# A change to a kernel

A Trainium2 kernel in Tile. Each change is traced through the code before it is run; then its result is given, and at the end why.

## The inputs

The reference program's inputs, by name, type and shape:

~~~text
x: float32 [12500, 128]
src: int32 [212500]
dst: int32 [212500]
edge_weight: float32 [212500]
L0_gnn_W1: float32 [128, 64]
L0_gnn_a_src1: float32 [64]
L0_gnn_a_dst1: float32 [64]
L0_gnn_b1: float32 [64]
L0_gnn_W2: float32 [64, 128]
L0_gnn_a_src2: float32 [128]
L0_gnn_a_dst2: float32 [128]
L0_gnn_b2: float32 [128]
L1_gnn_Wq: float32 [128, 128]
L1_gnn_bq: float32 [128]
L1_gnn_Wk: float32 [128, 128]
L1_gnn_bk: float32 [128]
L1_gnn_Wv: float32 [128, 128]
L1_gnn_bv: float32 [128]
L1_gnn_Wskip: float32 [128, 128]
L1_gnn_bskip: float32 [128]
L1_gnn_Wo: float32 [128, 128]
L1_gnn_bo: float32 [128]
L1_gnn_g1: float32 [128]
L1_gnn_b1: float32 [128]
L1_gnn_Wf1: float32 [128, 512]
L1_gnn_bf1: float32 [512]
L1_gnn_Wf2: float32 [512, 128]
L1_gnn_bf2: float32 [128]
L1_gnn_g2: float32 [128]
L1_gnn_b2: float32 [128]
L2_gnn_Wm: float32 [257, 128]
L2_gnn_bm: float32 [128]
L2_gnn_W1: float32 [256, 128]
L2_gnn_b1: float32 [128]
L2_gnn_W2: float32 [128, 128]
L2_gnn_b2: float32 [128]
~~~

## The kernel

This version passes the check below. Parts that the changes do not touch are left out, as marked.

~~~python
from contextlib import ExitStack
import concourse.bass as bass
import concourse.tile as tile
from concourse import mybir
from concourse.bass import ds
from concourse.masks import make_identity
from concourse._compat import with_exitstack
F32 = mybir.dt.float32
I32 = mybir.dt.int32
BF16 = mybir.dt.bfloat16
F8 = mybir.dt.float8e4
AF = mybir.ActivationFunctionType
ALU = mybir.AluOpType
AX = mybir.AxisListType
SPQ = mybir.EngineType.SP
ACTQ = mybir.EngineType.Activation
N = 12500
E = 212500
P = 128
T = (N + P - 1) // P
NP = T * P
LAST = N - (T - 1) * P
D = 128
HID = 64
H = 8
HD = D // H
FF = 512
CH = (E + P - 1) // P
U = 17
GS = 3
NG = (U + GS - 1) // GS
WB, WF = 3, 3
VW = U + WB + WF
EW = VW * P
RC = (CH + P - 1) // P
CP = RC * P
assert U * T >= CH
K = 16
SP_ = 125
SF = E // SP_
W = 340
# ... lines 42 to 47 stand in the diff
FAR = 255.0
LN_EPS = 1e-5
SM_EPS = 1e-16
@with_exitstack
def gnn_kernel(ctx, tc, a, out):
    nc = tc.nc
    V, S, GP, PE, SY = nc.vector, nc.scalar, nc.gpsimd, nc.tensor, nc.sync
    PSUM = bass.MemoryType.PSUM
    dram = ctx.enter_context(tc.tile_pool(name="dram", bufs=1, space=bass.MemoryType.DRAM))
    const = ctx.enter_context(tc.tile_pool(name="const", bufs=1))
    psp = tc.tile_pool(name="ps", bufs=2, space=PSUM)
    ps_now = psp.__enter__(), {"mm": 2, "b": 2, "t": 2, "h": 2}
    src_e = dram.tile([EP, 1], F32, name="src_e")
    ew_e = dram.tile([EP, 1], F32, name="ew_e")
    dst_e = dram.tile([EP, 1], F32, name="dst_e")
    firsts_d = dram.tile([NB, 1], F32, name="firsts_d")
    list_d = dram.tile([T, 1], I32, name="list_d")
    gen_d = dram.tile([NP, XW], F32, name="gen_d")
    nf_d = dram.tile([5, P], BF16, name="nf_d")
    ww_d = dram.tile([3, D], BF16, name="ww_d")
    feat_d = dram.tile([T, 5, EW], BF16, name="feat_d")
    last_d = dram.tile([T, 5, EW], BF16, name="last_d")
    ewf_d = dram.tile([3, CP * P], BF16, name="ewf_d")
    first_d = dram.tile([1, (CP + 16) * P], BF16, name="first_d")
    xd = dram.tile([NP, D], F32, name="xd")
    x2d = dram.tile([NP, 2 * D], F32, name="x2d")
    st_d = dram.tile([T, P, VW * P], F8, name="st_d")
    se_d = dram.tile([T, P, VW * P], F8, name="se_d")
    t1 = dram.tile([NP, HID + 2], F32, name="t1")
# ... lines 77 to 81 left out
    ident = const.tile([P, P], F32, name="ident")
    make_identity(nc, ident)
    ones = const.tile([P, P], F32, name="ones")
    V.memset(ones, 1.0)
    eps = const.tile([P, 1], F32, name="eps")
    V.memset(eps, LN_EPS)
    jslot_i = const.tile([P, K], I32, name="jslot_i")
    GP.iota(jslot_i, pattern=[[1, K]], base=0, channel_multiplier=0)
    jslot = const.tile([P, K], F32, name="jslot")
    V.tensor_copy(jslot, jslot_i)
    nid_i = const.tile([P, T], I32, name="nid_i")
    GP.iota(nid_i, pattern=[[P, T]], base=0, channel_multiplier=1)
    nid = const.tile([P, T], F32, name="nid")
    V.tensor_copy(nid, nid_i)
    AD = const.tile([P, T], F32, name="AD")
    MX = const.tile([P, T], F32, name="MX")
    RS = const.tile([P, T], F32, name="RS")
    NM = const.tile([P, T], F32, name="NM")
    IDX = const.tile([P, CP], I32, name="IDX")
    FIRST = const.tile([P, CP], BF16, name="FIRST")
    ADX = const.tile([P, T, 3, 2], BF16, name="ADX")
    FLAG = const.tile([P, T], I32, name="FLAG")
    LIST = const.tile([1, T], I32, name="LIST")
    NOV = const.tile([1, 1], I32, name="NOV")
    NCH = const.tile([1, T], I32, name="NCH")
    ROWG = const.tile([P, T], F32, name="ROWG")
    DEGG = const.tile([P, T], F32, name="DEGG")
    def psum(shape, tag, name):
        pool, banks = ps_now
# ... lines 111 to 117 stand in the diff
    def line(ap):
        return ap.rearrange("(o n) -> o n", o=1)
    def col(name):
        return load(name, [P, 1], a[name].rearrange("(p o) -> p o", o=1))
    def row(name):
        n = a[name].shape[0]
        return load(name, [P, n], a[name].partition_broadcast(P))
    w1x = const.tile([P, HID + 2], F32, name="w1x")
    w2x = const.tile([HID, D + 2], F32, name="w2x")
    avs = {}
    for wx, cols, n in ((w1x, HID, "1"), (w2x, D, "2")):
        S.dma_start(wx[:, :cols], a["L0_gnn_W" + n])
        avs[n] = const.tile([cols, 2], F32, name="av" + n)
# ... lines 131 to 213 stand in the diff
            b = pool.tile(shape, BF16, name=f"{name}b{i}")
            S.copy(b, x)
            parts.append(b)
            if i < 2:
                V.tensor_tensor(x, x, b, ALU.subtract)
        return parts
    def square(pool, x, shape, name):
        i = x
        V.tensor_tensor(i, x, x, ALU.mult)
        yield
        hi = pool.tile(shape, BF16, name=name + "hi")
        S.copy(hi, i)
        yield
        lo = pool.tile(shape, BF16, name=name + "lo")
        V.tensor_tensor(lo, i, hi, ALU.subtract)
        yield
        return hi, lo
    blocks = dst_e[0:E, :].rearrange("(b w) o -> b (w o)", w=W)
    def lower(pool, first, target, n, name):
        j1 = pool.tile([n, NB], F32, name=name + "j1")
        nblk = pool.tile([n, 1], F32, name=name + "nb")
        V.tensor_scalar(j1, first[:n, :], target, None, op0=ALU.is_lt, op1=ALU.add,
                        accum_out=nblk)
        blk = pool.tile([n, 1], F32, name=name + "bk")
        V.tensor_scalar(blk, nblk, -1.0, 0.0, op0=ALU.add, op1=ALU.max)
        blk_i = pool.tile([n, 1], I32, name=name + "bi")
        V.tensor_copy(blk_i, blk)
        db = pool.tile([n, W], F32, name=name + "db")
        GP.indirect_dma_start(out=db, out_offset=None, in_=blocks,
                              in_offset=bass.IndirectOffsetOnAxis(ap=blk_i[:, 0:1], axis=0))
        j2 = pool.tile([n, W], F32, name=name + "j2")
        within = pool.tile([n, 1], F32, name=name + "wi")
        V.tensor_scalar(j2, db, target, None, op0=ALU.is_lt, op1=ALU.add, accum_out=within)
        r = pool.tile([n, 1], F32, name=name + "rw")
        V.scalar_tensor_tensor(r, blk, float(W), within, op0=ALU.mult, op1=ALU.add)
        return r
    NF = const.tile([5, P], BF16, name="NF")
    WW = const.tile([9, D], BF16, name="WW")
    B3 = const.tile([3, 5 * D], BF16, name="B3")
    ones3 = const.tile([3, P], BF16, name="ones3")
    V.memset(ones3, 1.0)
    def chunks(out, x, on):
        o = out.rearrange("p (r b) -> p r b", b=RC)
        for b0 in range(0, RC, 4):
            n = min(4, RC - b0)
            px = psum([P, 4, P], "b", "px")
            for b in range(n):
                PE.transpose(px[:, b, :], x[:, (b0 + b) * P:(b0 + b + 1) * P], ident)
            yield
            on(o[:, :, b0:b0 + n].rearrange("p r b -> p b r"), px[:, :n, :])
    def small_rows(rp):
        ni_ = rp.tile([1, P], I32, name="ni_")
        GP.iota(ni_, pattern=[[1, P]], base=0, channel_multiplier=0)
        n_ = rp.tile([1, P], F32, name="n_")
        V.tensor_copy(n_, ni_)
        m2 = rp.tile([1, P], BF16, name="m2")
        V.tensor_scalar_mul(m2, n_, -2.0)
        hi, lo = yield from square(rp, n_, [1, P], "n2")
        o1 = rp.tile([1, P], BF16, name="o1")
        V.memset(o1, 1.0)
# ... lines 274 to 279 stand in the diff
            SY.dma_start(WW[3 * i:3 * i + 3, :],
# ... lines 281 to 325 stand in the diff
        V.tensor_scalar_mul(tn1, tn, -1.0)
        tn2 = wp.tile([P, 1], F32, name="tn2")
# ... lines 328 to 344 stand in the diff
        yield
        flag = wp.tile([1, T], F32, name="flag")
        V.tensor_copy(flag, p2[:1, :T])
        zr = wp.tile([1, T], F32, name="zr")
        V.memset(zr, 0.0)
        ord_ = wp.tile([1, T], F32, name="ord_")
        V.tensor_tensor_scan(ord_, flag, zr, 0.0, op0=ALU.add, op1=ALU.add)
        V.tensor_copy(NOV, ord_[:, T - 1:T])
        at = wp.tile([1, T], F32, name="at")
        V.scalar_tensor_tensor(at, flag, -float(2 * T), ord_, op0=ALU.mult, op1=ALU.add)
        V.tensor_scalar_add(at, at, float(2 * T - 1))
        yield
        pfl = psum([P, P], "mm", "pfl")
        PE.matmul(pfl[:, :T], ones[0:1, :], flag, start=True, stop=True)
        p3 = psum([P, P], "mm", "p3")
        PE.transpose(p3[:T, 0:1], at, ident[0:1, 0:1])
        yield
        V.tensor_copy(FLAG, pfl[:, :T])
        at_i = wp.tile([T, 1], I32, name="at_i")
        V.tensor_copy(at_i, p3[:T, 0:1])
        GP.indirect_dma_start(out=list_d, in_=tid, in_offset=None,
                              out_offset=bass.IndirectOffsetOnAxis(ap=at_i[:, 0:1], axis=0),
                              bounds_check=T - 1, oob_is_err=False)
        SY.dma_start(LIST, list_d.rearrange("(p t) c -> p (t c)", p=1))
        yield
        yield from chunks(IDX, sd, V.tensor_copy)
        ch = wp.tile([P, RC * P], F32, name="ch")
        V.tensor_tensor(ch, dd[:, 1:], dd[:, :RC * P], ALU.not_equal)
        yield
        yield from chunks(FIRST, ch, S.copy)
        m = wp.tile([P, RC * P], BF16, name="m")
        S.mul(m, ch, -BIG)
        SY.dma_start(first_d[0, P:(CP + 1) * P].rearrange("(p f) -> p f", p=P), m)
        yield
        dl = w
        V.tensor_scalar(dl, w, tn1[:T, :], FAR, op0=ALU.add, op1=ALU.min)
        V.tensor_scalar_max(dl, dl, -1.0)
        yield
        xb = wp.tile([T, EW], BF16, name="xb")
        S.copy(xb, dl)
        SY.dma_start(feat_d[:, 2, :], xb)
        hi, lo = yield from square(wp, dl, [T, EW], "q")
# ... lines 387 to 395 stand in the diff
        st = dp.tile([P, GT, V.BN_STATS_DIM], F32, name="st")
        for j in range(GT):
            V.bn_stats(st[:, j, :], x[:, j, :])
        yield
        mv = dp.tile([P, GT, V.BN_AGGR_DIM], F32, name="mv")
        for j in range(GT):
            V.bn_aggr(mv[:, j, :], st[:, j, :])
        yield
        rs = RS[:, at]
# ... lines 405 to 407 left out
        V.scalar_tensor_tensor(NM[:, at], mv[:, :, 0], -1.0, rs, op0=ALU.mult, op1=ALU.mult)
        yield
        pm = psum([P, 512], "h", "pm")[:, :GT * (HID + 2)].rearrange("p (t c) -> p t c", t=GT)
        for j0, n in ((0, 4), (4, GT - 4)):
            h = dp.tile([P, 4, D], F32, name="h")
            for j in range(n):
                t = t0 + j0 + j
# ... lines 415 to 417 left out
            pt = psum([P, 4, P], "t", "pt")
            for j in range(n):
                PE.transpose(pt[:, j, :], h[:, j, :], ident)
            yield
            hT = dp.tile([P, 4, P], F32, name="hT")
            (V.tensor_copy if j0 else S.copy)(hT[:, :n, :], pt[:, :n, :])
            yield
            for j in range(n):
                PE.matmul(pm[:, j0 + j, :], hT[:, j, :], w1x, start=True, stop=True)
            yield
        r = dp.tile([P, GT, HID + 2], F32, name="r")
        V.memset(r[:, :, HID:HID + 1], 1.0)
        S.copy(r[:, :, :HID], pm[:, :, :HID])
        V.tensor_copy(AM[:, at, :], pm[:, :, HID:])
        yield
        V.tensor_copy(r[:, :, HID + 1:], AM[:, at, 0:1])
        SY.dma_start(t1[t0 * P:(t0 + GT) * P, :].rearrange("(t p) c -> p t c", p=P), r)
        yield
    def logits_of_loops(dp):
        V.tensor_copy(AD, AM[:, :, 1])
        e0 = dp.tile([P, T], F32, name="e0")
        V.tensor_add(e0, AM[:, :, 0], AD)
        V.scalar_tensor_tensor(MX, e0, 0.2, e0, op0=ALU.mult, op1=ALU.max)
        am = dp.tile([P, T, 2], F32, name="am")
        V.tensor_copy(am[:, :, 0], AD)
        V.tensor_copy(am[:, :, 1], MX)
        for i in range(3):
# ... lines 445 to 523 stand in the diff
        st = w_([P, V.BN_STATS_DIM], "st")
        V.bn_stats(st, src)
        mv = w_([P, V.BN_AGGR_DIM], "mv")
        V.bn_aggr(mv, st)
        yield
        S.activation(rs, mv[:, 1:2], AF.Sqrt, bias=eps)
        yield
        V.reciprocal(rs, rs)
        V.tensor_scalar(nm, mv[:, 0:1], rs, -1.0, op0=ALU.mult, op1=ALU.mult)
# ... lines 533 to 535 left out
        S.activation(h, x, AF.Relu, bias=NM[:, t:t + 1], scale=RS[:, t:t + 1])
        return h
    def pre(t, x):
        yield from norm(x, RS[:, t:t + 1], NM[:, t:t + 1])
# ... lines 540 to 542 left out
    def features(src, t, c=D):
        x = w_([P, c], "x", 4)
        if src is not a["x"] or t < T - 1:
            SY.dma_start(x, src[rows(t), :])
# ... lines 547 to 550 left out
    def transposed(src, cols=D):
        pt = psum([P, 512], "mm", "pt")
# ... lines 553 to 569 left out
    def gat_begin(t, hT, wx, c, table):
        pm = psum([P, 512], "mm", "pm")
        PE.matmul(pm[:, :c + 2], hT, wx, start=True, stop=True)
        yield
        r = w_([P, D + 2], "gr")
        S.copy(r[:, :c], pm[:, :c])
# ... lines 576 to 586 left out
        V.tensor_copy(ADX[:, t, 0, :], am)
        V.tensor_tensor(rest, am, ADX[:, t, 0, :], ALU.subtract)
        V.tensor_copy(ADX[:, t, 1, :], rest)
        V.tensor_tensor(ADX[:, t, 2, :], rest, ADX[:, t, 1, :], ALU.subtract)
    def gat_end(r, c, bias):
        z = w_([P, 1], "z")
        V.tensor_scalar_add(z, r[:, c:c + 1], SM_EPS)
        V.reciprocal(z, z)
# ... lines 595 to 601 stand in the diff
        yield
        oT = yield from transposed(o, HID)
        yield from gat_begin(t, oT, w2x, D, t2)
    def after_gat2(t, r, x):
        o = gat_end(r, D, b02)
        xx = w_([P, 2 * D], "xx")
        V.tensor_add(xx[:, :D], x, o)
        V.tensor_add(xx[:, D:], xx[:, :D], bn2)
        SY.dma_start(x2d[rows(t), :], xx)
        yield
        hT = yield from transposed((yield from pre(t, xx[:, :D])))
        pm = psum([P, 512], "mm", "pm")
        PE.matmul(pm[:, :3 * D], hT, wqkv, start=True, stop=False)
        PE.matmul(pm[:, :3 * D], ones3, B3[:, :3 * D], start=False, stop=True)
        yield
        q3 = work.tile([P, 3 * D], BF16, name="q3_")
        q, rest = pm[:, :D], w_([P, D], "rest")
        S.copy(q3[:, :D], q)
        r = w_([P, D + XW], "kv")
        S.copy(r[:, :D], pm[:, D:2 * D])
        v = r[:, D:].rearrange("p (h d) -> p h d", h=H)
        S.copy(v[:, :, :HD], pm[:, 2 * D:3 * D].rearrange("p (h d) -> p h d", h=H))
        V.memset(v[:, :, HD:], 1.0)
# ... lines 625 to 632 left out
    def after_attn(t, r, x):
# ... lines 634 to 642 left out
        pt = psum([P, 512], "mm", "pt")
# ... lines 644 to 657 left out
        S.activation(y, po, AF.Identity, bias=nm, scale=rs)
        yield
        pt = psum([P, 512], "mm", "pt")
# ... lines 661 to 665 left out
        pf = psum([P, FF // P, P], "mm", "pf")
# ... lines 667 to 674 left out
        PE.matmul(p2, yT, ident, start=True, stop=False)
# ... lines 676 to 682 left out
        S.activation(u, p2, AF.Identity, bias=nm2, scale=rs2)
# ... lines 684 to 740 left out
    def listed(table, c, begin, chunk, wid, ew=False, dt=F32):
        with tc.tile_pool(name="loop", bufs=1) as lp, tc.tile_pool(name="edge", bufs=1) as ed:
# ... lines 743 to 749 left out
            at = lp.tile([P, 1], F32, name="l_at")
# ... lines 751 to 755 left out
            n_over = nc.values_load(NOV[0:1, 0:1], min_val=0, max_val=T)
# ... lines 757 to 794 left out
    def gat_listed(table, c):
        def begin(t, st):
            h, m, s, acc, ad, res = (st[k] for k in ("h", "m", "s", "acc", "ad", "res"))
            SY.dma_start(h[:, :c + 2], table[ds(t * P, P), :])
            V.tensor_copy(ad, AD[:, ds(t, 1)])
            V.tensor_copy(acc[:, :c], h[:, :c])
            V.memset(s[:, 0:1], 1.0)
            V.tensor_copy(m[:, 0:1], MX[:, ds(t, 1)])
            def end():
                V.tensor_copy(res[:, :c], acc[:, :c])
                V.tensor_copy(res[:, c:c + 1], s[:, 0:1])
            return end
        def chunk(g, mk, ng, st):
            m, s, acc, ad, ed = (st["m"][:, 0:1], st["s"][:, 0:1], st["acc"][:, :c], st["ad"],
                                 st["ed"])
            e = ed.tile([P, K], F32, name="e")
            V.tensor_scalar(e, g[:, :, c + 1], ad, None, op0=ALU.add)
            V.scalar_tensor_tensor(e, e, 0.2, e, op0=ALU.mult, op1=ALU.max)
            V.tensor_add(e, e, ng)
            cm = ed.tile([P, 1], F32, name="cm")
            V.reduce_max(cm, e, AX.X)
            nm = ed.tile([P, 1], F32, name="nm")
            V.tensor_scalar(nm, cm, m, -1.0, op0=ALU.max, op1=ALU.mult)
            corr = ed.tile([P, 1], F32, name="corr")
            S.activation(corr, m, AF.Exp, bias=nm)
            ex = ed.tile([P, K], F32, name="ex")
            S.activation(ex, e, AF.Exp, bias=nm)
            V.tensor_scalar_mul(m, nm, -1.0)
            cs = ed.tile([P, 1], F32, name="cs")
            p = ed.tile([P, K], F32, name="p")
            V.scalar_tensor_tensor(p, ex, 1.0, mk, op0=ALU.mult, op1=ALU.mult, accum_out=cs)
            V.scalar_tensor_tensor(s, s, corr, cs, op0=ALU.mult, op1=ALU.add)
            h = g[:, :, :c]
            V.tensor_mul(h, h, p.unsqueeze(2).to_broadcast([P, K, c]))
            red = ed.tile([P, D], F32, name="red")
            V.reduce_sum(red[:, :c], over_slots(h), AX.X)
            V.scalar_tensor_tensor(acc, acc, corr, red[:, :c], op0=ALU.mult, op1=ALU.add)
        listed(table, c + 2, begin, chunk, c + 1)
# ... lines 833 to 877 left out
    def max_chunk(g, mk, ng, st):
        acc, ew, ed = st["acc"][:, :D], st["ew"], st["ed"]
# ... lines 880 to 912 left out
    RG = 4
    RU = RG * NG
    def last_rows(pool):
        tn_i = pool.tile([T, 1], I32, name="tn_i", bufs=1)
# ... lines 917 to 923 left out
        for c0 in range(0, EW, n):
            n = min(n, EW - c0)
            rd_ = pool.tile([T, 4 * P + 1], F32, name="lrd")
# ... lines 927 to 957 left out
        feats, bufs = feat_d, 18
# ... lines 959 to 965 left out
        def load(self, u):
            yield
# ... lines 968 to 1053 left out
    def edge_pass(name, table, wid, dt, wids, work_of, post, extra=()):
        nonlocal ps_now
        w = work_of
        with tc.tile_pool(name=name, bufs=2) as pool, \
                tc.tile_pool(name="ps_" + name, bufs=1, space=PSUM) as pp, tc.manual_schedule():
            ps_now, w.pool, w.table, w.wid, w.dt, w.wids = (pp, w.banks), pool, table, wid, dt, wids
            cal = {}
            def at(r, rank, g):
                cal.setdefault(r, []).append((rank, g))
            for u in range(T):
                r0 = u * RU
                at(r0 - RU, 0, w.load(u))
                at(r0 + RU - 4, 0, w.load2(u))
                for i, _ in enumerate(groups_of(u)):
                    at(r0 - RU + i * RG, 0, w.gather(u, i))
                    at(r0 + i * RG, 5, w.e1(u, i))
                    if w.e2_at is not None:
                        at(r0 + w.e2_at[i], 4, w.e2(u, i))
                if w.chain_at is not None:
                    at(r0 + w.chain_at, 3, w.chain(u))
                n = len(w.batches(u))
                rt = r0 + w.tile_at
                at(rt - RU, 0, w.tile_load(u))
                at(rt, 0, w.x_load(u))
                for b in range(n):
                    at(rt + RU - 9 - 3 * (n - 1 - b), 2, w.batch(u, b, n))
                at(rt + RU - 4, 1, w.ends(u, post))
            for g in extra:
                at(0, 1, g(pool))
            live, r = [], min(cal)
            while live or cal:
                live += cal.pop(r, [])
                live.sort(key=lambda g: g[0])
                live = [g for g in live if next(g[1], live) is not live]
                r += 1
# ... lines 1089 to 1096 left out
    def spread(u, f, sts, c, n, each):
# ... lines 1098 to 1100 left out
        lo = max(c, U - WB)
# ... lines 1102 to 1105 left out
        for i in range(len(todo) + lag):
            if i >= lag:
                t, c0, at, m = todo[i - lag]
# ... lines 1109 to 1111 left out
            if lag and 1 <= i <= len(todo):
                _, _, at, m = todo[i - 1]
# ... lines 1114 to 1143 left out
    def node_max(pool, lg, n0, k, h, pb):
# ... lines 1145 to 1171 left out
        pb = pb[:, :k * r].rearrange("p (s r) -> p s r", s=k)
# ... lines 1173 to 1184 left out
    class gat(Pass):
# ... lines 1186 to 1193 left out
        def load(self, u):
            if self.made:
                self.f[u] = None
                self.st[u] = self.node_hots(u)
            else:
                self.f[u] = nodes_of(self.pool, u)
            yield
# ... lines 1201 to 1230 left out
        def chain(self, u):
# ... lines 1232 to 1237 left out
            pb = yield from node_max(pool, lg, self.n0[u], 1, 1, ps_)
# ... lines 1239 to 1250 left out
            lo = self.lo[u] = pool.tile([P, U, 2], F32, name="lo")
# ... lines 1252 to 1290 left out
    class attn(Pass):
        bufs, source, width = 17, x2d, 2 * D
# ... lines 1293 to 1298 left out
        def load(self, u):
            self.st[u] = self.node_hots(u)
            for t in (u, u + 1):
                if t < T and t not in self.q:
                    self.q[t] = self.pool.tile([P, 3 * D], BF16, name="q", bufs=5)
                    SY.dma_start(self.q[t], tq[rows(t), :])
            yield
# ... lines 1306 to 1326 left out
        def chain(self, u):
# ... lines 1328 to 1332 left out
            pb = yield from node_max(pool, lg, self.n0[u], 3, H, ps_)
# ... lines 1334 to 1353 left out
    class maximum(Pass):
        feats, bufs, source, made = last_d, 20, xd, False
# ... lines 1356 to 1360 left out
        def load(self, u):
            pool = self.pool
            e0, n = u * U * P, chunks_of(u) * P
            w = self.w[u] = pool.tile([9, U * P], BF16, name="w", bufs=3)
            for i in range(3):
                SY.dma_start(w[3 * i:3 * i + 3, :n], ewf_d[:, e0:e0 + n])
            n0 = self.n0[u] = pool.tile([P, U * P], BF16, name="n0", bufs=3)
            SY.dma_start(n0[:, :n], first_d[0, P + e0:P + e0 + n].partition_broadcast(P))
            yield
        def e1(self, u, i):
            pool = self.pool
            c0, m = groups_of(u)[i]
            cols = slice(c0 * P, (c0 + m) * P)
# ... lines 1374 to 1381 left out
            V.tensor_tensor_scan(fm[:, :m, :].rearrange("p j e -> p (j e)"), self.n0[u][:, cols],
                                 pg, self.prev, op0=ALU.add, op1=ALU.max)
            self.prev = fm[:, m - 1, P - 1:P]
            yield
            pt = by4("x", "pt_f")
            for j in range(m):
                PE.transpose(pt[:, j, :], fm[:, j, :], ident)
            yield
            ft = pool.tile([P, GS, D + 1], F32, name="xf", bufs=12)
            V.memset(ft[:, :, D:], 1.0)
            S.copy(ft[:, :m, :D], pt[:, :m, :])
# ... lines 1393 to 1395 left out
        def result(self, t, acc):
            r = yield from self.summed(acc, D + 1)
            self.listed_too(t, r)
            return r
    class total(maximum):
        bufs, made = 24, True
        tile_at = 10
        banks = {"acc": 2, "mm": 2}
        def load(self, u):
            yield
        def e1(self, u, i):
            c0, m = groups_of(u)[i]
# ... lines 1408 to 1415 stand in the diff
    edge_pass("attn", tkv, D + XW, F32, XW, attn(), after_attn)
    with tc.tile_pool(name="wwp", bufs=1) as wp:
        ww = wp.tile([P, D], F32, name="ww")
        SY.dma_start(ww, a["L2_gnn_Wm"][2 * D, :].partition_broadcast(P))
        def with_ww(g, mk, ng, st):
            st["ww"] = ww
            max_chunk(g, mk, ng, st)
        plain_listed(ts_, D, -BIG, True, with_ww)
    edge_pass("max", ts_, D, F32, D + 1, maximum(), after_max)
    plain_listed(th, D + 1, 0.0, False, sum_chunk)
    edge_pass("sum", th, D + 1, F32, D + 1, total(), after_sum)
def sort_edges(tc, a, dram, psum, ident, tri, src_e, ew_e, dst_e):
    nc = tc.nc
    V, S, G, PE, SY = nc.vector, nc.scalar, nc.gpsimd, nc.tensor, nc.sync
    B = SP_
    cnt_d = dram.tile([NP, 1], F32, name="cnt_d")
    start_d = dram.tile([NP, 1], F32, name="start_d")
    rank_d = dram.tile([E, 1], F32, name="rank_d")
    def at(ix):
        return bass.IndirectOffsetOnAxis(ap=ix[:, 0:1], axis=0)
    def col(ap, e, n):
        return ap[ds(e, n)].rearrange("(p o) -> p o", o=1)
    with tc.tile_pool(name="sort", bufs=1) as sp:
        low = sp.tile([B, B], F32, name="low")
        V.memset(low, 1.0)
        G.affine_select(out=low, in_=low, compare_op=ALU.is_gt, fill=0.0, base=0,
                        pattern=[[-1, B]], channel_multiplier=1)
        zero = sp.tile([P, T], F32, name="zero")
# ... lines 1444 to 1473 left out
        run = sp.tile([P, T], F32, name="run")
        V.tensor_tensor_scan(run, cnt, zero, 0.0, op0=ALU.add, op1=ALU.add)
        pt = psum([P, P], "mm", "pt")
# ... lines 1477 to 1482 left out
        V.tensor_tensor_scan(runs, tots, zrow, 0.0, op0=ALU.add, op1=ALU.add)
        V.tensor_sub(runs, runs, tots)
        pb = psum([P, P], "mm", "pb")
        PE.transpose(pb[:, :1], runs, ident[:1, :1])
        base = sp.tile([P, 1], F32, name="base")
        V.tensor_copy(base, pb[:, :1])
        V.tensor_sub(run, run, cnt)
        V.tensor_scalar(run, run, base, None, op0=ALU.add)
# ... lines 1491 to 1536 left out
~~~

## The check

Each version is built for the chip and then run in the instruction-level simulator with its race detector on. The run must end, and the outputs must be finite and agree with the reference within bounds. A version can fail by a data race, a semaphore race, a deadlock, NaN or inf, wrong values, a read of memory that it has not written, or a refusal by the build. The simulator fills memory that was never written with NaN and refuses most reads of bytes that still belong to an earlier tile. Tile gives a tile its slot at its first write; tiles of one tag take their slots in the order in which the code first writes them, while other ready work may be reordered; a deadlock over slots is found when the kernel is built.

## Change 1, to the kernel above

~~~diff
--- before.py
+++ after.py
@@ -42,6 +42,7 @@
 NB = E // W
 EP = max((U * (T - 1) + U + WF) * P + 1, CP * P)
 GT = 7
+XB = 7
 XW = D + H
 HV = HD + 1
 BIG = 1.0e30
@@ -111,7 +112,7 @@
         return pool.tile(shape, F32, tag=tag, name=name, bufs=banks[tag])
     def load(name, shape, src):
         w = const.tile(shape, F32, name="w_" + name)
-        S.dma_start(w, src)
+        SY.dma_start(w, src)
         return w
     def mat(name):
         return load(name, list(a[name].shape), a[name])
@@ -131,83 +132,57 @@
         for i, c in enumerate(("src", "dst")):
             S.dma_start(avs[n][:, i:i + 1],
                         a[f"L0_gnn_a_{c}{n}"].rearrange("(p o) -> p o", o=1))
+    work = ctx.enter_context(tc.tile_pool(name="work", bufs=2))
+    epool = tc.tile_pool(name="edges", bufs=1)
+    ep = epool.__enter__()
+    rd_ = ep.tile([T, EW + 2], F32, name="raw_d")
+    dd = ep.tile([P, RC * P + 1], F32, name="dd")
+    sd = ep.tile([P, RC * P], F32, name="sd")
+    ed_ = ep.tile([P, RC * P], F32, name="ed_")
+    def rows_of(out, src, step, at, n):
+        m = out.shape[1]
+        lo = -(-max(0, -at) // step)
+        hi = (E - at - m) // step + 1
+        if lo > 0:
+            k = -at
+            S.dma_start(out[0:1, k:], src[0:m - k].rearrange("(p f) -> p f", p=1))
+        while lo < min(hi, n):
+            k = min(hi, n) - lo
+            k = k // 16 * 16 or k
+            first = src[at + lo * step:at + lo * step + 1]
+            S.dma_start(out[lo:lo + k, :],
+                        bass.AP(first.tensor, first.offset, [[step, k], [1, m]]))
+            lo += k
+        for p in range(lo, n):
+            k = E - at - p * step
+            if k > 0:
+                S.dma_start(out[p:p + 1, :k],
+                            src[E - k:E].rearrange("(p f) -> p f", p=1))
+    rd_i, dd_i, sd_i = (t.bitcast(I32) for t in (rd_, dd, sd))
+    k = WB * P + 1
+    GP.iota(rd_i[0:1, :k], pattern=[[1, k]], base=-k, channel_multiplier=0)
+    k = E - (U * P * (T - 1) - WB * P - 1)
+    GP.iota(rd_i[96:, k:], pattern=[[1, EW + 2 - k]], base=4 * NP, channel_multiplier=0)
+    GP.memset(dd_i[0:1, 0:1], -1)
+    k = E - (P - 1) * RC * P
+    GP.iota(dd_i[96:, k + 1:], pattern=[[1, RC * P - k]], base=4 * NP, channel_multiplier=0)
+    GP.memset(sd_i[96:, k:], 0)
+    GP.memset(ed_[96:, k:], 0.0)
+    rows_of(dd_i, a["dst"], RC * P, -1, P)
+    rows_of(sd_i, a["src"], RC * P, 0, P)
+    rows_of(rd_i, a["dst"], U * P, -WB * P - 1, T)
+    rows_of(ed_, a["edge_weight"], RC * P, 0, P)
     xpool = tc.tile_pool(name="xin", bufs=1)
     xp = xpool.__enter__()
-    xs_in = []
-    for t0 in range(0, T, GT):
-        x = xp.tile([P, GT, D], F32, name=f"x{t0}")
+    def x_in(t0):
+        x = xp.tile([P, GT, D], F32, name="x_in", bufs=XB)
         n = min(GT, T - 1 - t0)
-        S.dma_start(x[:, :n, :],
-                    a["x"][t0 * P:(t0 + n) * P, :].rearrange("(t p) c -> p t c", p=P))
+        SY.dma_start(x[:, :n, :],
+                     a["x"][t0 * P:(t0 + n) * P, :].rearrange("(t p) c -> p t c", p=P))
         if n < GT:
             V.memset(x[:, n, :], 0.0)
-            S.dma_start(x[:LAST, n, :], a["x"][(T - 1) * P:N, :])
-        xs_in.append(x)
-    wqkv = const.tile([P, 3 * D], F32, name="wqkv")
-    brow = const.tile([1, 5 * D], F32, name="brow")
-    for i, c in enumerate("qkv"):
-        S.dma_start(wqkv[:, i * D:(i + 1) * D], a["L1_gnn_W" + c])
-        S.dma_start(brow[:, i * D:(i + 1) * D], line(a["L1_gnn_b" + c]))
-    b01, b02 = row("L0_gnn_b1"), row("L0_gnn_b2")
-    wskip, wo = mat("L1_gnn_Wskip"), mat("L1_gnn_Wo")
-    wf1 = mat("L1_gnn_Wf1")
-    wf2 = load("wf2", [P, FF // P, D], a["L1_gnn_Wf2"].rearrange("(k p) c -> p k c", p=P))
-    bskip = col("L1_gnn_bskip")
-    bf1 = load("bf1", [P, FF // P], a["L1_gnn_bf1"].rearrange("(k p) -> p k", p=P))
-    bo = load("bo", [1, D], line(a["L1_gnn_bo"]))
-    S.dma_start(brow[:, 4 * D:], line(a["L1_gnn_bf2"]))
-    g1, bn1, g2, bn2 = col("L1_gnn_g1"), col("L1_gnn_b1"), row("L1_gnn_g2"), row("L1_gnn_b2")
-    wres = const.tile([P, D], F32, name="wres")
-    wd = load("wd", [P, D], a["L2_gnn_Wm"][0:D, :])
-    ws = load("ws", [P, D], a["L2_gnn_Wm"][D:2 * D, :])
-    bm = row("L2_gnn_bm")
-    wa = load("wa", [P, D], a["L2_gnn_W1"][0:D, :])
-    wb = load("wb", [P, D], a["L2_gnn_W1"][D:2 * D, :])
-    bh = load("bh", [P, 1], a["L2_gnn_b1"].rearrange("(p o) -> p o", o=1))
-    wu, bu = mat("L2_gnn_W2"), row("L2_gnn_b2")
-    wwr = const.tile([1, D], F32, name="wwr")
-    S.dma_start(wwr, a["L2_gnn_Wm"][2 * D:2 * D + 1, :])
-    with tc.tile_pool(name="edges", bufs=1) as ep:
-        flat = lambda ap: ap.rearrange("(p f) -> p f", p=SP_)
-        dflat = lambda t: t[0:E, :].rearrange("(p f) o -> p (f o)", p=SP_)
-        di = ep.tile([SP_, SF], I32, name="di")
-        ni = ep.tile([SP_, SF], I32, name="ni")
-        si = ep.tile([SP_, SF], I32, name="si")
-        SY.dma_start(di, flat(a["dst"]))
-        SY.dma_start(si, flat(a["src"]))
-        V.memset(ni[:, SF - 1:SF], N)
-        SY.dma_start(ni[0:SP_ - 1, :],
-                     a["dst"][1:1 + (SP_ - 1) * SF].rearrange("(p f) -> p f", f=SF))
-        SY.dma_start(ni[SP_ - 1:SP_, 0:SF - 1],
-                     a["dst"][(SP_ - 1) * SF + 1:E].rearrange("(p f) -> p f", p=1))
-        df = ep.tile([SP_, SF], F32, name="df")
-        sf = ep.tile([SP_, SF], F32, name="sf")
-        V.tensor_copy(df, di)
-        S.copy(sf, si)
-        SY.dma_start(dflat(dst_e), df)
-        SY.dma_start(dflat(src_e), sf)
-        SY.dma_start(dflat(ew_e), flat(a["edge_weight"]))
-        pad = ep.tile([1, EP - E], F32, name="pad")
-        V.memset(pad, 0.0)
-        tail = lambda t: t[E:EP, :].rearrange("(p f) o -> p (f o)", p=1)
-        SY.dma_start(tail(src_e), pad)
-        SY.dma_start(tail(ew_e), pad)
-        pad_i = ep.tile([1, EP - E], I32, name="pad_i")
-        GP.iota(pad_i, pattern=[[1, EP - E]], base=4 * NP, channel_multiplier=0)
-        pad2 = ep.tile([1, EP - E], F32, name="pad2")
-        V.tensor_copy(pad2, pad_i)
-        SY.dma_start(tail(dst_e), pad2)
-        falls = ep.tile([SP_, SF], F32, name="falls")
-        V.tensor_tensor(falls, ni, di, ALU.is_lt)
-        nf = ep.tile([SP_, 1], F32, name="nf")
-        V.tensor_reduce(nf, falls, AX.X, ALU.max)
-        pf = psum([P, P], "mm", "pf")
-        PE.matmul(pf[:1, :1], nf, ones[:SP_, :1], start=True, stop=True)
-        unsorted = ep.tile([1, 1], I32, name="unsorted")
-        V.tensor_copy(unsorted, pf[:1, :1])
-        r_unsorted = nc.values_load(unsorted[0:1, 0:1], min_val=0, max_val=SP_)
-    with tc.If(r_unsorted > 0):
-        sort_edges(tc, a, dram, psum, ident, None, src_e, ew_e, dst_e)
+            SY.dma_start(x[:LAST, n, :], a["x"][(T - 1) * P:N, :])
+        return x
     def three(pool, x, shape, name):
         parts = []
         for i in range(3):
@@ -274,6 +249,23 @@
         for k, x in enumerate((hi, lo, m2, o1, o1)):
             SY.dma_start(nf_d[k:k + 1, :], x)
         SY.dma_start(NF, nf_d)
+    def weight_rows(pool):
+        n = RC * P // 4
+        for i in range(4):
+            cols = slice(i * n, (i + 1) * n)
+            x = pool.tile([P, n], F32, name="ew_x")
+            SY.dma_start(x, flat(ew_e)[:, cols])
+            for j in range(RG):
+                yield
+            for k in range(3):
+                b = pool.tile([P, n], BF16, name="ew_b")
+                S.copy(b, x)
+                SY.dma_start(ewf_d[k].rearrange("(p f) -> p f", p=P)[:, cols], b)
+                yield
+                if k < 2:
+                    V.tensor_tensor(x, x, b, ALU.subtract)
+                    yield
+        rp = pool
         for i, x in enumerate(three(rp, wwr, [1, D], "ww")):
             SY.dma_start(ww_d[i:i + 1, :], x)
         for i in range(3):
@@ -281,45 +273,69 @@
                          ww_d[i:i + 1, :].rearrange("o c -> (o c)").partition_broadcast(3))
         for i, x in enumerate(three(rp, brow, [1, 5 * D], "br")):
             SY.dma_start(B3[i:i + 1, :], x)
-    def prepared(wp):
-        flat = lambda d: d[0:CP * P, :].rearrange("(p f) o -> p (f o)", p=P)
-        rd_ = wp.tile([T, EW + 2], F32, name="raw_d")
-        V.memset(rd_[0:1, :WB * P + 1], -1.0)
-        SY.dma_start(rd_[0:1, WB * P + 1:],
-                     dst_e[0:EW + 1 - WB * P, :].rearrange("(p f) o -> p (f o)", p=1))
-        at1 = dst_e[(U - WB) * P - 1:(U - WB) * P, :]
+        yield
+    flat = lambda d: d[0:CP * P, :].rearrange("(p f) o -> p (f o)", p=P)
+    def in_order(wp):
+        V.tensor_copy(dd, dd_i)
+        yield
+        falls = wp.tile([P, RC * P], BF16, name="falls")
+        nf = wp.tile([P, 1], F32, name="nf")
+        V.scalar_tensor_tensor(falls, dd[:, 1:], 0.0, dd[:, :RC * P], op0=ALU.add, op1=ALU.is_lt,
+                               accum_out=nf)
+        yield
+        V.tensor_copy(sd, sd_i)
+        pf = psum([P, P], "mm", "pf")
+        PE.matmul(pf[:1, :1], nf, ones[:, :1], start=True, stop=True)
+        yield
+        V.tensor_copy(rd_, rd_i)
+        V.tensor_scalar_min(unsorted, pf[:1, :1], 1.0)
+        yield
+        pad_i = wp.tile([1, EP - CP * P], I32, name="pad_i")
+        GP.iota(pad_i, pattern=[[1, EP - CP * P]], base=5 * NP, channel_multiplier=0)
+        pad = wp.tile([1, EP - CP * P], F32, name="pad")
+        V.tensor_copy(pad, pad_i)
+        zero = wp.tile([1, EP - CP * P], F32, name="zero")
+        GP.memset(zero, 0.0)
+        for d, x, y in ((dst_e, dd[:, 1:], pad), (src_e, sd, zero), (ew_e, ed_, zero)):
+            SY.dma_start(flat(d), x)
+            SY.dma_start(d[CP * P:EP, :].rearrange("(p f) o -> p (f o)", p=1), y)
+            yield
+    def from_lists():
+        k = WB * P + 1
+        SY.dma_start(rd_[0:1, k:], dst_e[0:EW + 2 - k, :].rearrange("(p f) o -> p (f o)", p=1))
+        at1 = dst_e[U * P - k:U * P - k + 1, :]
         SY.dma_start(rd_[1:, :], bass.AP(at1.tensor, at1.offset, [[U * P, T - 1], [1, EW + 2]]))
-        sd = wp.tile([P, RC * P], F32, name="sd")
         SY.dma_start(sd, flat(src_e))
-        dd = wp.tile([P, RC * P + 1], F32, name="dd")
-        V.memset(dd[0:1, 0:1], -1.0)
         SY.dma_start(dd[0:1, 1:], dst_e[0:RC * P, :].rearrange("(p f) o -> p (f o)", p=1))
         before = dst_e[RC * P - 1:RC * P, :]
         SY.dma_start(dd[1:, :], bass.AP(before.tensor, before.offset,
                                         [[RC * P, P - 1], [1, RC * P + 1]]))
-        ed_ = wp.tile([P, RC * P], F32, name="ed_")
-        SY.dma_start(ed_, flat(ew_e))
+    def fixed(wp):
         zb = wp.tile([1, 15 * P], BF16, name="zb")
-        V.memset(zb, 0.0)
+        GP.memset(zb, 0.0)
         SY.dma_start(first_d[:, 0:P], zb[:, :P])
         SY.dma_start(first_d[:, (CP + 1) * P:], zb)
-        z = wp.tile([P, 7 * XW], F32, name="zeros")
-        GP.memset(z, 0.0)
-        gz = gen_d.rearrange("(p t) c -> p (t c)", p=P)
-        for k in range(T // 7):
-            SY.dma_start(gz[:, k * 7 * XW:(k + 1) * 7 * XW], z)
-        tn_i = wp.tile([P, 1], I32, name="tn_i")
-        GP.iota(tn_i, pattern=[[0, 1]], base=0, channel_multiplier=P)
-        tid = wp.tile([T, 1], I32, name="tid")
-        GP.iota(tid, pattern=[[0, 1]], base=0, channel_multiplier=1)
         none = wp.tile([1, T], I32, name="none")
         GP.memset(none, 0)
         SY.dma_start(list_d.rearrange("(p t) c -> p (t c)", p=1), none)
         o1 = wp.tile([T, EW], BF16, name="o1")
         GP.memset(o1, 1.0)
+        z = wp.tile([P, 7 * XW], F32, name="zeros")
+        GP.memset(z, 0.0)
+        yield
         for k in (0, 1):
             SY.dma_start(feat_d[:, k, :], o1)
-        yield
+            yield
+        gz = gen_d.rearrange("(p t) c -> p (t c)", p=P)
+        for k in range(T // 7):
+            SY.dma_start(gz[:, k * 7 * XW:(k + 1) * 7 * XW], z)
+            if k % 2:
+                yield
+    def prepared(wp):
+        tn_i = wp.tile([P, 1], I32, name="tn_i")
+        GP.iota(tn_i, pattern=[[0, 1]], base=0, channel_multiplier=P)
+        tid = wp.tile([T, 1], I32, name="tid")
+        GP.iota(tid, pattern=[[0, 1]], base=0, channel_multiplier=1)
         tn = wp.tile([P, 1], F32, name="tn")
         V.tensor_copy(tn, tn_i)
         tn1 = wp.tile([P, 1], F32, name="tn1")
@@ -328,17 +344,16 @@
         V.tensor_scalar_add(tn2, tn, float(P))
         yield
         w = rd_[:, 1:EW + 1]
-        eq = wp.tile([T, EW], BF16, name="eq")
-        V.tensor_tensor(eq[:, P:], w[:, P:], w[:, :EW - P], ALU.is_equal)
-        V.memset(eq[0:1, :(WB + 1) * P], 0.0)
-        yield
+        eq = wp.tile([T, EW - P], BF16, name="eq")
         long_ = wp.tile([T, 1], F32, name="long_")
-        V.tensor_reduce(long_, eq[:, P:], AX.X, ALU.max)
+        V.scalar_tensor_tensor(eq, w[:, P:], 0.0, w[:, :EW - P], op0=ALU.add, op1=ALU.is_equal,
+                               accum_out=long_)
         yield
         f = wp.tile([T, 2], F32, name="f")
         V.tensor_scalar(f[:, 0:1], rd_[:, 0:1], tn[:T, :], long_, op0=ALU.is_ge, op1=ALU.max)
         V.tensor_scalar(f[:, 1:2], rd_[:, EW + 1:], tn2[:T, :], f[:, 0:1], op0=ALU.is_lt,
                         op1=ALU.max)
+        V.tensor_scalar_min(f[:, 1:2], f[:, 1:2], 1.0)
         yield
         p2 = psum([P, P], "mm", "p2")
         PE.transpose(p2[:1, :T], f[:, 1:2], ident[:T, :T])
@@ -387,9 +402,6 @@
         for k, y in ((3, hi), (4, lo)):
             SY.dma_start(feat_d[:, k, :], y)
         yield
-        for i, x in enumerate(three(wp, ed_, [P, RC * P], "ew")):
-            SY.dma_start(ewf_d[i].rearrange("(p f) -> p f", p=P), x)
-            yield
     AM = const.tile([P, T, 2], F32, name="AM")
     def before_gat1(dp, t0, x):
         at = slice(t0, t0 + GT)
@@ -445,79 +457,127 @@
             V.tensor_copy(ADX[:, :, i, :], am)
             if i < 2:
                 V.tensor_tensor(am, am, ADX[:, :, i, :], ALU.subtract)
-    def run(gens, every, also=None, start=0):
+    def run(gens, every, also):
         gens, live, more, turn = iter(gens), [], True, 0
-        while more or live or also is not None:
+        while more or live or also:
             if more and turn % every == 0:
                 g = next(gens, None)
                 more = g is not None
                 if more:
                     live.append(g)
             live = [g for g in live if next(g, live) is not live]
-            if also is not None and turn >= start and next(also, live) is live:
-                also = None
+            also = [g for g in also if next(g, also) is not also]
             turn += 1
-    with tc.manual_schedule(), tc.tile_pool(name="prepared", bufs=1) as wp, \
-            tc.tile_pool(name="before", bufs=3) as dp:
-        late = prepared(wp)
-        next(late)
-        S.mul(wqkv[:, :D], wqkv[:, :D], float(HD) ** -0.5)
-        S.mul(brow[:, :D], brow[:, :D], float(HD) ** -0.5)
-        with tc.tile_pool(name="fold", bufs=1) as fp:
-            for wx, rows_, cols, n in ((w1x, P, HID, "1"), (w2x, HID, D, "2")):
-                pt = psum([P, P], "mm", "pt")
-                PE.transpose(pt[:cols, :rows_], wx[:, :cols], ident[:rows_, :rows_])
-                wt = fp.tile([cols, rows_], F32, name="wt" + n)
-                V.tensor_copy(wt, pt[:cols, :rows_])
-                pv = psum([P, P], "mm", "pv")
-                PE.matmul(pv[:rows_, :2], wt, avs[n], start=True, stop=True)
-                V.tensor_copy(wx[:, cols:cols + 2], pv[:rows_, :2])
+    unsorted = const.tile([1, 1], I32, name="unsorted")
+    some = const.tile([1, 1], I32, name="some")
+    order = tc.manual_schedule()
+    order.__enter__()
+    xs_in = [x_in(t0) for t0 in range(0, XB * GT, GT)]
+    wqkv = const.tile([P, 3 * D], F32, name="wqkv")
+    brow = const.tile([1, 5 * D], F32, name="brow")
+    for i, c in enumerate("qkv"):
+        SY.dma_start(wqkv[:, i * D:(i + 1) * D], a["L1_gnn_W" + c])
+        SY.dma_start(brow[:, i * D:(i + 1) * D], line(a["L1_gnn_b" + c]))
+    b01, b02 = row("L0_gnn_b1"), row("L0_gnn_b2")
+    wskip, wo = mat("L1_gnn_Wskip"), mat("L1_gnn_Wo")
+    wf1 = mat("L1_gnn_Wf1")
+    wf2 = load("wf2", [P, FF // P, D], a["L1_gnn_Wf2"].rearrange("(k p) c -> p k c", p=P))
+    bskip = col("L1_gnn_bskip")
+    bf1 = load("bf1", [P, FF // P], a["L1_gnn_bf1"].rearrange("(k p) -> p k", p=P))
+    bo = load("bo", [1, D], line(a["L1_gnn_bo"]))
+    SY.dma_start(brow[:, 4 * D:], line(a["L1_gnn_bf2"]))
+    g1, bn1, g2, bn2 = col("L1_gnn_g1"), col("L1_gnn_b1"), row("L1_gnn_g2"), row("L1_gnn_b2")
+    wres = const.tile([P, D], F32, name="wres")
+    wd = load("wd", [P, D], a["L2_gnn_Wm"][0:D, :])
+    ws = load("ws", [P, D], a["L2_gnn_Wm"][D:2 * D, :])
+    bm = row("L2_gnn_bm")
+    wa = load("wa", [P, D], a["L2_gnn_W1"][0:D, :])
+    wb = load("wb", [P, D], a["L2_gnn_W1"][D:2 * D, :])
+    bh = load("bh", [P, 1], a["L2_gnn_b1"].rearrange("(p o) -> p o", o=1))
+    wu, bu = mat("L2_gnn_W2"), row("L2_gnn_b2")
+    wwr = const.tile([1, D], F32, name="wwr")
+    SY.dma_start(wwr, a["L2_gnn_Wm"][2 * D:2 * D + 1, :])
+    with tc.tile_pool(name="prepared", bufs=1) as wp, tc.tile_pool(name="before", bufs=3) as dp:
+        def fold(wx, rows_, cols, n):
+            pt = psum([P, P], "mm", "pt")
+            PE.transpose(pt[:cols, :rows_], wx[:, :cols], ident[:rows_, :rows_])
+            yield
+            wt = wp.tile([cols, rows_], F32, name="wt" + n)
+            V.tensor_copy(wt, pt[:cols, :rows_])
+            yield
+            pv = psum([P, P], "mm", "pv")
+            PE.matmul(pv[:rows_, :2], wt, avs[n], start=True, stop=True)
+            yield
+            V.tensor_copy(wx[:, cols:cols + 2], pv[:rows_, :2])
+            yield
+        def folds():
+            for _ in range(40):
+                yield
+            yield from fold(w2x, HID, D, "2")
+            S.mul(wqkv[:, :D], wqkv[:, :D], float(HD) ** -0.5)
+            S.mul(brow[:, :D], brow[:, :D], float(HD) ** -0.5)
             pt = psum([P, P], "mm", "pt")
             PE.transpose(pt, wskip, ident)
-            wt = fp.tile([P, D], F32, name="wst")
+            yield
+            wt = wp.tile([P, D], F32, name="wst")
             V.tensor_copy(wt, pt)
+            yield
             pv = psum([P, P], "mm", "pv")
             PE.matmul(pv, wt, wo, start=True, stop=True)
+            yield
             V.tensor_add(wres, pv, ident)
             pv = psum([P, P], "mm", "pv")
             PE.matmul(pv[:1, :], bskip, wo, start=True, stop=True)
+            yield
             V.tensor_add(brow[:, 3 * D:4 * D], pv[:1, :], bo)
+            yield
+        for _ in fold(w1x, P, HID, "1"):
+            pass
         def others():
-            yield from late
-            yield from small_rows(wp)
-        run((before_gat1(dp, i * GT, x) for i, x in enumerate(xs_in)), 5, others(), 6)
+            for _ in range(4):
+                yield
+            yield from in_order(wp)
+            yield from prepared(wp)
+        def tiles():
+            for i in range(T // GT):
+                if 2 <= i < T // GT - XB + 2:
+                    xs_in.append(x_in((i - 2 + XB) * GT))
+                yield before_gat1(dp, i * GT, xs_in[i])
+        run(tiles(), 5, [others(), fixed(wp), small_rows(wp), folds()])
         logits_of_loops(dp)
+        V.tensor_tensor(some, NOV, unsorted, ALU.add)
     xpool.__exit__(None, None, None)
-    with tc.tile_pool(name="prep", bufs=1) as pp:
-        n_over = nc.values_load(NOV[0:1, 0:1], min_val=0, max_val=T)
-        with tc.For_i(0, n_over) as i:
-            t = nc.values_load(LIST[0:1, ds(i, 1)], min_val=0, max_val=T - 1)
-            db = pp.tile([SP_, SF], F32, name="db")
-            SY.dma_start(db, dst_e[0:E, :].rearrange("(p f) o -> p (f o)", p=SP_))
-            fb = pp.tile([SP_, SF // W], F32, name="fb")
-            V.tensor_copy(fb, db.rearrange("p (b w) -> p b w", w=W)[:, :, 0])
-            SY.dma_start(firsts_d.rearrange("(p b) o -> p (b o)", p=SP_), fb)
-            first = pp.tile([P, NB], F32, name="first")
-            SY.dma_start(first, firsts_d.rearrange("b o -> (b o)").partition_broadcast(P))
-            tg = pp.tile([P, 1], F32, name="tg")
-            V.tensor_copy(tg, nid[:, ds(t, 1)])
-            r0 = lower(pp, first, tg, P, "pa")
-            tg1 = pp.tile([P, 1], F32, name="tg1")
-            V.tensor_scalar_add(tg1, tg, 1.0)
-            r1 = lower(pp, first, tg1, P, "pb")
-            dg = pp.tile([P, 1], F32, name="dg")
-            V.tensor_sub(dg, r1, r0)
-            V.tensor_copy(ROWG[:, ds(t, 1)], r0)
-            V.tensor_copy(DEGG[:, ds(t, 1)], dg)
-            pt = psum([P, P], "mm", "pt")
-            PE.transpose(pt[:1, :], dg, ident)
-            mxd = pp.tile([1, 1], F32, name="mxd")
-            V.reduce_max(mxd, pt[:1, :], AX.X)
-            mxi = pp.tile([1, 1], I32, name="mxi")
-            V.tensor_scalar_add(mxi, mxd, float(K - 1))
-            V.tensor_scalar(NCH[0:1, ds(i, 1)], mxi, K.bit_length() - 1, None,
-                            op0=ALU.arith_shift_right)
-    work = ctx.enter_context(tc.tile_pool(name="work", bufs=2))
+    order.__exit__(None, None, None)
+    def places():
+        with tc.tile_pool(name="prep", bufs=1) as pp:
+            n_over = nc.values_load(NOV[0:1, 0:1], min_val=0, max_val=T)
+            with tc.For_i(0, n_over) as i:
+                t = nc.values_load(LIST[0:1, ds(i, 1)], min_val=0, max_val=T - 1)
+                db = pp.tile([SP_, SF], F32, name="db")
+                SY.dma_start(db, dst_e[0:E, :].rearrange("(p f) o -> p (f o)", p=SP_))
+                fb = pp.tile([SP_, SF // W], F32, name="fb")
+                V.tensor_copy(fb, db.rearrange("p (b w) -> p b w", w=W)[:, :, 0])
+                SY.dma_start(firsts_d.rearrange("(p b) o -> p (b o)", p=SP_), fb)
+                first = pp.tile([P, NB], F32, name="first")
+                SY.dma_start(first, firsts_d.rearrange("b o -> (b o)").partition_broadcast(P))
+                tg = pp.tile([P, 1], F32, name="tg")
+                V.tensor_copy(tg, nid[:, ds(t, 1)])
+                r0 = lower(pp, first, tg, P, "pa")
+                tg1 = pp.tile([P, 1], F32, name="tg1")
+                V.tensor_scalar_add(tg1, tg, 1.0)
+                r1 = lower(pp, first, tg1, P, "pb")
+                dg = pp.tile([P, 1], F32, name="dg")
+                V.tensor_sub(dg, r1, r0)
+                V.tensor_copy(ROWG[:, ds(t, 1)], r0)
+                V.tensor_copy(DEGG[:, ds(t, 1)], dg)
+                pt = psum([P, P], "mm", "pt")
+                PE.transpose(pt[:1, :], dg, ident)
+                mxd = pp.tile([1, 1], F32, name="mxd")
+                V.reduce_max(mxd, pt[:1, :], AX.X)
+                mxi = pp.tile([1, 1], I32, name="mxi")
+                V.tensor_scalar_add(mxi, mxd, float(K - 1))
+                V.tensor_scalar(NCH[0:1, ds(i, 1)], mxi, K.bit_length() - 1, None,
+                                op0=ALU.arith_shift_right)
     def w_(shape, name, bufs=None):
         return work.tile(shape, F32, name=name, bufs=bufs)
     def norm(src, rs, nm):
@@ -595,7 +655,6 @@
         o = w_([P, D], "go")
         V.scalar_tensor_tensor(o[:, :c], r[:, :c], z, bias, op0=ALU.mult, op1=ALU.add)
         return o[:, :c]
-    psp.__exit__(None, None, None)
     def after_gat1(t, r, x):
         o = gat_end(r, HID, b01)
         S.activation(o, o, AF.Relu)
@@ -1408,8 +1467,23 @@
             for j in range(m):
                 self.rhs[u * U + c0 + j] = self.gs[u, i], j
             yield
-    gat_listed(t1, HID)
-    edge_pass("gat1", t1, HID + 2, F32, HID + 1, gat(HID), after_gat1, [last_rows])
+    some_r = nc.values_load(some[0:1, 0:1], min_val=0, max_val=T + 1)
+    with tc.If(some_r > 0):
+        unsorted_r = nc.values_load(unsorted[0:1, 0:1], min_val=0, max_val=1)
+        with tc.If(unsorted_r > 0):
+            sort_edges(tc, a, dram, psum, ident, None, src_e, ew_e, dst_e)
+            from_lists()
+            with tc.tile_pool(name="again", bufs=1) as wp:
+                none = wp.tile([1, T], I32, name="none_")
+                V.memset(none, 0)
+                SY.dma_start(list_d.rearrange("(p t) c -> p (t c)", p=1), none)
+                for _ in prepared(wp):
+                    pass
+        places()
+        gat_listed(t1, HID)
+    epool.__exit__(None, None, None)
+    psp.__exit__(None, None, None)
+    edge_pass("gat1", t1, HID + 2, F32, HID + 1, gat(HID), after_gat1, [last_rows, weight_rows])
     gat_listed(t2, D)
     edge_pass("gat2", t2, D + 2, F32, D + 1, gat(D, a["x"]), after_gat2)
     attn_listed()
~~~

### Trace

1. The diff in order.
   - `XB = 7` sets the buffers of tag `x_in`. `load` moves from the ACT queue to the SP queue.
   - `work` now opens before `edges` (`rd_`, `dd`, `sd`, `ed_`). `rows_of` loads integers through bitcast views. `x_in` replaces fourteen tiles, and the old edge load and sort branch go.
   - `small_rows` loses the `WW` and `B3` part, which moves to a new `weight_rows(pool)`, with `ewf_d`.
   - `in_order`, `from_lists` and `fixed` are new. `prepared` loses loads and memsets, and takes its flags from `accum_out`.
   - `run` takes several side generators. `folds` shares PSUM tag `mm`.
   - `places` becomes a function. `some` gates sort, `places` and `gat_listed(t1)`. `epool` and `psp` close before gat1.

2. Constants: T = 98, NP = 12544, CH = 1661, RC = 13, CP = 1664, CP*P = 212992, EW = 2944, EP = 1669*128+1 = 213633, EP-CP*P = 641.

3. Is every byte of `rd_` written?
   - Step is 2176, `at` = -385, m = 2946. Row 0: iota fills 0..384 with -385..-1, and the DMA fills 385.. from `src[0:2561]`.
   - `lo` = 1 and `hi` = 209939//2176+1 = 97, so one DMA of 96 rows covers 1..96. Row 96 ends at 211457, inside E.
   - Row 97 gets 212500+385-211072 = 1813 elements. Iota covers 1813..2945 (1133). It also touches row 96, which the later DMA overwrites; Tile tracks that overlap. Coverage is complete.

4. Same for `dd`: m = 1665, `lo` = 1, `hi` = 127. 126 rows go as 112 then 14, since `14 // 16 * 16 or 14` is 14. Row 127 takes 1173, and the iota starts at k+1 = 1173 with 492 elements. Cell [0,0] is -1. For `sd` and `ed_`, 127 rows go as 112 and 15, row 127 takes 1172, and the memsets start at 1172. All full.

5. Are the operands legal? Starts at partition 96 with 2 or 32 partitions stay in one quadrant. GpSimd touches only SBUF. `V.tensor_copy(dd, dd_i)` converts in place on exactly equal addresses. The Trainium skill's VectorE page warns of partial overlap in 2-port mode; equal addresses are not that case, since each port reads an element before writing it. The integers stay below 2^24.

6. Do the new tests keep their meaning? `falls` is `dd[:, 1:] < dd[:, :RC*P]`, summed. Pads rise from 50176, so a sorted list gives 0. `tensor_scalar_min(unsorted, ..., 1.0)` keeps the load bound of 1. In `eq`, row 0 starts with distinct negatives, and positions 384..511 compare dst with negatives, so the removed memset is not needed. `long_` is now a count; `f[:,1:2]` is clamped to 1 before the transpose, so `ord_` and `NOV` stay counts.

7. Order against DRAM. `fixed` writes `list_d` in turn 0, while the indirect write comes near turn 17. `dst_e` is written over 0..212991 and its tail of 641, so every element `from_lists` reads (up to 1791+96*2176+2946 = 213633) exists. `ew_e` is filled before `weight_rows` reads it.

8. Is there a slot cycle on `o1`? `fixed` and `small_rows` both name a tile `o1` in `wp` with one buffer, under manual order. `fixed` writes it in turn 0 and issues its DMAs in turns 1 and 2. `small_rows` spends turns 0, 1 and 2 in `square` and first writes its own `o1` in turn 3. The last reader precedes it.

9. Is there a slot cycle on `x_in`? Seven tiles are issued first. At i = 2 (turn 10) tile 7 is written into tile 0's slot. Generator 0 segments: stats 0, aggr 1, two for the scales up to `NM`, then relu 4, transpose 5, copy 6, matmul 7, second relu 8, taking one yield in each omitted group. The last read of x is near turn 8, before turn 10. The omitted lines hide the exact count, with one turn of slack. i = 8 creates tile 13, so all fourteen exist. t0 = 91 loads six tiles, zeroes the seventh and loads 84 rows.

10. Tag `mm`, two banks. `in_order` writes `pf` in turn 6 and reads it in 7. `p2` is written about 14 and read 15; `pfl` and `p3` are written 16 and read 17. `folds` begins in turn 40 and reads each tile one turn after writing it; its second `pv` follows the read of the first. No third live tile arises. Tags `h`, `t` and `b` keep their users.

11. Do the consumers of moved writes follow? `B3` is read in `after_gat2`, `WW` and `ewf_d` in the max pass. `weight_rows` finishes in gat1, because `edge_pass` loops `while live or cal`. `brow` is completed by `folds` before that. Shapes: 4*416 = 1664 columns per partition, matching `ewf_d`'s 212992/128. `RG` and `flat` are bound by then.

12. Second run of `prepared` on unsorted input. `dl = w` and the in-place `square` leave `rd_[0,1:385]` at 1.0, and `from_lists` reloads only from 385. Does this break values? Row 0 then compares equal, so tile 0 is flagged and goes to the listed path, which `places` serves from the sorted `dst_e`. A flagged tile is routed away, so an unneeded flag costs time; the selection lines are omitted.

13. The gate: `some` = `NOV + unsorted`, and after a resort `places` loads the new `NOV`. If `some` is 0, `NCH`, `ROWG` and `DEGG` stay unwritten, but the later listed loops run zero trips. `psp` is still open for `psum` in `places` and the sort.

14. Space while `prepared` is open, approximate bytes. Before, without const: x tiles 50176, `wp` about 97400, `dp` about 22000, in all 169600. Now: `edges` 31756, `x_in` 25088, `wp` about 63300, `dp` 22000, in all 142200, plus `work`. `work` may take about 27000 more than the passing peak without `work`; its printed tiles (`x` 4096, `xx` 2048, `kv` 2112, `gr` 1040 and others) suggest about 32000. Const adds roughly 36000, for about 210000 against the about 208 KiB usable that the Trainium skill's SBUF page gives. An exact total cannot be formed from omitted lines. The gat1 pool grows by about 14000 while the edge tiles are gone by then.

15. Weighing. No certain fault appears. The riskiest new access is the `x_in` DMA reusing slot 0 at turn 10, closed by the second relu near turn 8. The remaining doubts are the space sum and builder handling of bitcast views. The forecast is that the version builds and agrees with the reference.

Verdict before the run: it passes the check (chance of passing: 72 in 100).

### Result

The version passed the check. It also gave the right result on a Trainium2 chip.

## Why change 1 passed

A near version was refused by the build:

~~~text
AssertionError: assertion failed: !self.released
  line 1608, in kernel: gnn_kernel(tc, aps, out)
  line 1475, in gnn_kernel: sort_edges(tc, a, dram, psum, ident, None, src_e, ew_e, dst_e)
  line 1550, in sort_edges: pt = psum([P, P], "mm", "pt")
  line 112, in psum: return pool.tile(shape, F32, tag=tag, name=name, bufs=banks[tag])
~~~

From that version to this one:

~~~diff
--- before.py
+++ after.py
@@ -656,5 +656,4 @@
         V.scalar_tensor_tensor(o[:, :c], r[:, :c], z, bias, op0=ALU.mult, op1=ALU.add)
         return o[:, :c]
-    psp.__exit__(None, None, None)
     def after_gat1(t, r, x):
         o = gat_end(r, HID, b01)
@@ -1484,4 +1483,5 @@
         gat_listed(t1, HID)
     epool.__exit__(None, None, None)
+    psp.__exit__(None, None, None)
     edge_pass("gat1", t1, HID + 2, F32, HID + 1, gat(HID), after_gat1, [last_rows, weight_rows])
     gat_listed(t2, D)
~~~

The easiest break was the lifetime of pool `psp`. Before the change `sort_edges(...)` and the `places` code were traced ahead of `psp.__exit__(None, None, None)`, so the pool was open. The change moves both down into `with tc.If(some_r > 0):`, while `ps_now` still names that pool.

The near version left the exit above `def after_gat1`. Its build stopped with `!self.released`, through `sort_edges` at `pt = psum([P, P], "mm", "pt")` and `return pool.tile(...)`: a tile asked of a closed pool. The branch condition does not help, since the body is traced at build time.

This version closes `psp` after the `If`, beside `epool.__exit__`, so the sort, the second `prepared` and `places()` all find it open. The close still precedes `edge_pass`, which opens its own PSUM pool and rebinds `ps_now`. That matters too: `{"mm": 2, "b": 2, "t": 2, "h": 2}` makes eight one-bank buffers, and the Trainium skill's PSUM page gives eight banks. Leaving `psp` open across `edge_pass` is not run.

The deciding rule, that a released pool gives no tile, comes from the message.

The trace in hindsight. Step 13 holds the deciding fact, "`psp` is still open for `psum` in `places` and the sort", but in one clause and without quoting the moved exit. Step 15 ranked the `x_in` reuse as riskiest instead.

The coverage counts (1133, 492, 112 and 14), the 213633 bound and the turn counts of steps 7, 8 and 10 recount correctly.

Step 9 rested on yields in left-out lines, step 12 on left-out selection lines, and step 14 on guesses for const and `work`. The pass settles that the space fits, that the slots have no cycle and that the bitcast views are accepted. Whether any run took the unsorted branch is not shown.

To carry over. When a change moves code that calls a helper such as `psum` later in the trace, find where the pool behind the helper is closed and check that every moved call, also inside a runtime `If`, is traced before that close. Check as well that the pool closes before a later pool needs its PSUM banks.
